# A change to a kernel

A Trainium2 kernel in raw Bass. Each change is traced through the code before it is run; then its result is given, and at the end why.

## The inputs

The reference program's inputs, by name, type and shape:

~~~text
x: float32 [4, 512, 256]
ctx_1024: float32 [4, 512, 256]
g_xattn: float32 [2]
g_ffn: float32 [2]
L0_xattn_W_q: float32 [256, 256]
L0_xattn_W_k: float32 [256, 256]
L0_xattn_W_v: float32 [256, 256]
L0_xattn_W_o: float32 [256, 256]
L0_ffn_scores: float32 [1024, 8]
L0_ffn_expert_weights: float32 [1024, 2]
L0_ffn_expert_indices: int32 [1024, 2]
L0_ffn_w1: float32 [8, 256, 1024]
L0_ffn_w2: float32 [8, 1024, 256]
L0_ffn_bias: float32 [256]
L1_xattn_Wq: float32 [256, 256]
L1_xattn_bq: float32 [256]
L1_xattn_Wk: float32 [256, 256]
L1_xattn_bk: float32 [256]
L1_xattn_Wv: float32 [256, 256]
L1_xattn_bv: float32 [256]
L1_xattn_Wo: float32 [256, 256]
L1_xattn_bo: float32 [256]
L1_ffn_w_gate: float32 [768, 256]
L1_ffn_w_up: float32 [768, 256]
L1_ffn_w_down: float32 [256, 768]
~~~

## The kernel

This version passes the check below. Parts that the changes do not touch are left out, as marked.

~~~python
from contextlib import ExitStack
import numpy as np
import concourse.bass as bass
from concourse import mybir
F32 = mybir.dt.float32
F32R = mybir.dt.float32r
BF16 = mybir.dt.bfloat16
I32 = mybir.dt.int32
I16 = mybir.dt.int16
U16 = mybir.dt.uint16
U32 = mybir.dt.uint32
ALU = mybir.AluOpType
ACT = mybir.ActivationFunctionType
AX = mybir.AxisListType
P = 128
D = 256
KC = D // P
B, S = 4, 512
NT = B * S // P
TB = S // P
H, DK = 16, 16
G = 4
# ... lines 23 to 29 left out
QF = 768
QC = QF // P
# ... lines 32 to 41 left out
PIECES = QC * 2
BANKS = QC * B
SIGS = 2
# ... lines 45 to 48 left out
def build_program(nc, io, out):
    with ExitStack() as ctx:
        def sb(name, shape, dt=F32):
            return ctx.enter_context(nc.sbuf_tensor(name, shape, dt))
        def sem(name):
            return ctx.enter_context(nc.semaphore(name))
        PS = ctx.enter_context(nc.psum_tensor("PS", [P, 8, 512], F32))
        with nc.sbuf_tensor("BIG", [P, 32768], F32) as BIG, nc.sbuf_tensor("KSt", [P, 4 * G * S], BF16) as KSt, \
                nc.sbuf_tensor("Pt", [P, 4096], F32) as Pt, nc.sbuf_tensor("VS", [P, NG, TB, G, DK + 1], F32) as VS, \
                nc.sbuf_tensor("OT", [P, 2, S], F32) as OT, nc.sbuf_tensor("TT", [P, 2, D], F32) as TT, \
                nc.sbuf_tensor("WO", [P, KC, D], F32) as WO:
            pass
        WG = sb("WG", [P, 2, 2, KC, QF], F32R)
# ... lines 62 to 68 stand in the diff
        upper = sb("upper", [P, P])
        ones = sb("ones", [P, P])
        gates = sb("gates", [P, 4])
        tg = sb("tg", [P, 4])
        bias_row = sb("bias_row", [P, D])
        stats = sb("stats", [P, NT, 6])
        mv = sb("mv", [P, NT, 2])
        ve = sb("ve", [P, NT])
        sd = sb("sd", [P, NT])
# ... lines 78 to 97 left out
        before = sb("before", [P, ROUTED, E])
# ... lines 99 to 113 left out
        ws = sb("ws", [P, 3, 3, QC * D // BLOCK])
# ... lines 115 to 118 left out
        W1 = BIG[:, 0:E * KC * FF]
        W2 = BIG[:, E * KC * FF:2 * E * KC * FF]
        QS = BIG[:, 28672:32768].bitcast(BF16).rearrange("p (g h t) -> p g h t", g=NG, h=G)
        KS = KSt[:, :].rearrange("p (g h t) -> p g h t", g=NG, h=G)
        OALL = BIG[:, 24576:28672].rearrange("p (i n) -> p i n", i=NT)
        at = 0
        CT = BIG[:, at:at + 4096].rearrange("p (c t) -> p c t", c=KC); at += 4096
        XNT = BIG[:, at:at + 1024].rearrange("p (c t) -> p c t", c=KC); at += 1024
        PT = BIG[:, at:at + 3072].bitcast(BF16).rearrange("p (j r t) -> p j r t", j=4, r=PARTS); at += 3072
        VBS = BIG[:, at:at + B * TB * H * (DK + 1)].rearrange("p (b t h d) -> p b t h d", b=B, t=TB, h=H); at += B * TB * H * (DK + 1)
        VB_ONES = VBS.rearrange("p b t h d -> p (b t h) d")[:, :, DK:DK + 1]
        RB = BIG[:, at:at + 1024].rearrange("p (j t) -> p j t", j=2); at += 1024
        AW = BIG[:, at:at + 1536].rearrange("p (c n) -> p c n", c=3 * KC); at += 1536
        assert at <= E * KC * FF
        assert E * KC * FF <= 24576 - 3 * QC * D
# ... lines 134 to 136 left out
        XF = BIG[:, 6144:6144 + NT * D].rearrange("p (i n) -> p i n", i=NT)
# ... lines 138 to 218 left out
        xst_ready = sem("xst_ready")
        w1_staged = sem("w1_staged")
        h_done = sem("h_done")
        gelu_done = sem("gelu_done")
        y_done = sem("y_done")
        ys_ready = sem("ys_ready")
        ys_out = [sem(f"ys_out{q}") for q in range(2)]
        gathered = [sem(f"gathered{i}") for i in range(ROUTED)]
        combined = sem("combined")
# ... lines 228 to 234 stand in the diff
        nx_turned = sem("nx_turned")
        nxt_ready = sem("nxt_ready")
# ... lines 237 to 244 stand in the diff
        scales = sem("scales")
        q_magic = sem("q_magic")
        w_scales = sem("w_scales")
        qw_step = sem("qw_step")
        up_int = sem("up_int")
        sig_round = sem("sig_round")
        gate_scaled = sem("gate_scaled")
        o_scaled = sem("o_scaled")
        sig_done = sem("sig_done")
# ... lines 254 to 258 left out
        def moe_buffers():
            return dict(
                xs=k32[:, 0:512].rearrange("p (q n) -> p q n", q=2),
                xst=k32[:, 512:1024].rearrange("p (q n) -> p q n", q=2),
                ys=k32[:, 1024:1536].rearrange("p (q n) -> p q n", q=2),
                w1=Pt[:, :].rearrange("p (q c n) -> p q c n", q=2, c=KC),
                ht=[OT[:, :, :].rearrange("p q t -> p (q t)").rearrange("p (c n) -> p c n", c=FC),
                    VS[:, :, :, :, :].rearrange("p g t h d -> p (g t h d)")[:, 0:FF].rearrange("p (c n) -> p c n", c=FC)],
                got=BIG[:, 24576:28672].rearrange("p (k i n) -> p k i n", k=TOPK, i=ROUTED),
            )
# ... lines 269 to 279 stand in the diff
            )
        def quant_weight(k):
            w = Q["raw"][:, k * QC * D:(k + 1) * QC * D]
            return w, w.rearrange("p (b n) -> p b n", n=BLOCK), QC * D // BLOCK
        M = moe_buffers()
        Q = quant_buffers()
        def bank(i, k=1):
            return PS[:, i:i + k, :].rearrange("p a b -> p (a b)")
        ST = [bank(0, 2), bank(2, 2)]
        PV = bank(6)
        RING = [bank(4), bank(5), bank(7)]
# ... lines 291 to 311 left out
        def qk_bank(c):
            return bank(2 + c)
# ... lines 314 to 327 left out
        def wait(eng, s, value):
            if not isinstance(value, int) or value > 0:
                eng.wait_ge(s, value)
# ... lines 331 to 335 left out
        def over_tiles(eng, body, last=3):
# ... lines 337 to 342 left out
        def piece(ap, i):
            p, c = divmod(2 * i, QC)
            b = ORDER[1][p]
            return ap[:, c:c + 2, b * S:(b + 1) * S]
        def gate_piece(i):
            return piece(Q["gate"], i - 1) if i else gcol[:, 0:1]
        def sig_piece(i):
            return halves(Q["sig"][:, i % SIGS, :]) if i else gcol[:, 1:2]
        def halves(ap):
            return ap.rearrange("p (a n) -> p a n", a=2)
        def whole_piece(i):
            return halves(Q["whole"][:, i % WHOLES, :]) if i else gcol_int[:, 0:1]
        def steps_piece(i):
            return halves(Q["steps"][:, i % STEPS, :]) if i else gcol_steps[:, 0:1]
        def up_piece(i):
            return halves(Q["up"][:, i, :])
        def ups_piece(i):
            return halves(Q["ups"][:, i % UPS, :])
        def pair_banks(j):
# ... lines 362 to 368 stand in the diff
                return range(i - 1, i) if i > 0 else ()
            return range(i - 2, i - 1) if PAIRS_SOON + 1 < i <= PIECES else ()
        GATE_PARTS = PIECES + 1
        def gate_part(t):
            if t < PIECES - 1:
                return piece(Q["gate"], t), pair_banks(t), 2 * t + 2
            half = t - PIECES + 1
# ... lines 376 to 381 stand in the diff
        def tokens(i):
            return Q["gate"][:, :, i * P:(i + 1) * P]
        ORDER = [[0, 1, 2, 3], [2, 3, 0, 1]]
        FFN_A, FFN_B = range(0, 10), range(10, NT)
        FFN_PARTS = {"ffn_a": FFN_A, "ffn_b": FFN_B}
        ACT_B = range(13, NT)
        def x_tiles(some):
            return [x_tile(1, i) for i in some]
        def x_tile(layer, i):
# ... lines 391 to 417 left out
        def _(sp):
# ... lines 419 to 517 left out
            def load_quantised():
                raw = Q["raw"]
                sp.dma_start(raw[:, 0:QC * D].rearrange("p (c n) -> p c n", c=QC),
                             io["w_gate"].rearrange("(c p) n -> p c n", p=P)).then_inc(qw_in, 16)
                sp.dma_start(raw[:, QC * D:2 * QC * D].rearrange("p (c n) -> p c n", c=QC),
                             io["w_up"].rearrange("(c p) n -> p c n", p=P)).then_inc(qw_in, 16)
                sp.dma_start(raw[:, 2 * QC * D:].rearrange("p (c n) -> p c n", c=KC),
# ... lines 525 to 614 left out
        def _(gp):
# ... lines 616 to 637 left out
            def low_part(layer, kind, p, c):
                gp.wait_ge(mid_done, made(layer, kind, p, c) + 1)
                gp.tensor_tensor(part_of(kind, p, c, 2), RB[:, c, :], part_of(kind, p, c, 1), ALU.subtract).then_inc(lo_done, 1)
# ... lines 641 to 677 left out
            def split_max(n, g):
# ... lines 679 to 681 left out
                wait(gp, max_turned, s)
                gp.tensor_tensor(MP[:, :, 0, :], MX[:, q, :, :], zero, ALU.subtract).then_inc(max_link, 1)
                gp.wait_ge(max_link, 3 * s + 1)
                gp.tensor_tensor(MD[:, :, :], MX[:, q, :, :], MP[:, :, 0, :], ALU.subtract).then_inc(max_link, 1)
                gp.wait_ge(max_link, 3 * s + 2)
                gp.tensor_tensor(MP[:, :, 1, :], MD[:, :, :], zero, ALU.subtract).then_inc(max_link, 1)
                gp.wait_ge(max_link, 3 * s + 3)
                gp.tensor_tensor(MP[:, :, 2, :], MD[:, :, :], MP[:, :, 1, :], ALU.subtract).then_inc(max_parts, 1)
# ... lines 690 to 764 left out
            def quantise(k):
# ... lines 766 to 768 left out
                factor = ws[:, k, 2, 0:nb].unsqueeze(2).to_broadcast([P, nb, BLOCK])
                scale = ws[:, k, 1, 0:nb].unsqueeze(2).to_broadcast([P, nb, BLOCK])
                gp.tensor_tensor(wb, wb, factor, ALU.mult).then_inc(qw_step, 1)
                for first, op0, second, op1 in ((MAGIC, ALU.add, 1.0, ALU.mult),
                                                (MAGIC + 7.0, ALU.min, MAGIC - 8.0, ALU.max),
                                                (-MAGIC, ALU.add, 1.0, ALU.mult)):
                    steps += 1
                    gp.wait_ge(qw_step, steps)
                    gp.tensor_scalar(w, w, first, second, op0, op1).then_inc(qw_step, 1)
# ... lines 778 to 789 stand in the diff
                    ap = Q["xt"][:, c, b * S:(b + 1) * S]
                    gp.wait_ge(nx_ready, KC * p + c + 1)
                    gp.tensor_scalar(ap, ap, -MAGIC, 1.0, ALU.add, ALU.mult).then_inc(x_whole, 1)
                    gp.wait_ge(x_whole, KC * (p - 1) + c + 1)
                    gp.tensor_tensor(XL[:, c, b * S:(b + 1) * S], ap, XH[:, c, b * S:(b + 1) * S].bitcast(F32),
# ... lines 795 to 807 stand in the diff
            load_weight(act, 0, 2, awv_in)
            load_context(act, 0, 1)
            load_weight(act, 0, 0, awq_in)
            load_context(act, 0, 2)
            load_context(act, 0, 3)
            act.wait_ge(gp_consts, 4)
            act.activation(table[:, :], zrow[:, 0:1], ACT.Sqrt)
            def norm(name):
                act.wait_ge(ln_var, NORM_NO[name] + 1)
                cols = norm_cols(name)
                act.activation(sd[:, cols], ve[:, cols], ACT.Sqrt).then_inc(ln_sd, 1)
            def high_part(layer, kind, p, c):
                act.wait_ge(qk_done, made(layer, kind, p, c) + 1)
                wait(act, part_out[slot(kind, p, c)], landed(layer, kind, p))
# ... lines 822 to 824 left out
                else:
                    act.activation(part_of(kind, p, c, 0), qk_bank(c), ACT.Copy).then_inc(hi_done, 1)
            def middle_part(layer, kind, p, c):
                act.wait_ge(r_done, made(layer, kind, p, c) + 1)
                act.activation(part_of(kind, p, c, 1), RB[:, c, :], ACT.Copy).then_inc(mid_done, 1)
# ... lines 830 to 834 left out
            def copy_xnt(layer, p, c):
# ... lines 836 to 838 left out
                act.activation(XNT[:, c, :], bank(c), ACT.Copy).then_inc(xnt_evac, 1)
# ... lines 840 to 844 left out
            def take_half(layer, p, half):
                act.wait_ge(v_done, 2 * (B * layer + p) + half + 1)
                act.activation(value_rows(p)[:, 2 * half:2 * half + 2, :, 0:DK].rearrange("p t h d -> p (t h) d"),
                               bank(6).rearrange("p (t d) -> p t d", d=DK), ACT.Copy).then_inc(v_taken, 1)
# ... lines 849 to 960 left out
            def copy_out(s, q):
                act.wait_ge(pv_done, 4 * (s + 1))
                wait(act, ot_turned, s - 1)
                act.activation(OT[:, q, :], PV, ACT.Copy).then_inc(ot_ready, 1)
            def copy_max(n, g, turned):
                act.wait_ge(max_turned, NG * n + g + 1)
                wait(act, max_rows[(g + 2) % NG], 16 * (n + g // 2))
                act.activation(MR[:, g % 2, :], turned[0:PARTS * G, 0:S // 2].bitcast(BF16),
                               ACT.Copy).then_inc(max_copied, 1)
# ... lines 970 to 972 left out
            def attention(layer):
                def batch(n, first, last):
                    for g in range(NG):
                        s = NG * n + g
                        for kc in range(TB):
                            u = 4 * s + kc
                            for half in range(2):
                                act.wait_ge(st_done, 2 * u + half + 1)
                                wait(act, pv_done, u - 1)
                                act.activation(PP[:, 2 * (kc % 2) + half, :, :].rearrange("p h t -> p (h t)"),
                                               ST[half], ACT.Exp, scale=DK ** -0.5).then_inc(exp_done, 1)
                            if kc == 0 and not (first and g == 0):
                                copy_out(s - 1, (g + 1) % 2)
                            if kc == 1 and not (last and g == NG - 1):
                                copy_max(n + (g + 1) // NG, (g + 1) % NG, LAST_MAX if last and g == 2 else TURNED_MAX)
                                load_max_rows(n + (g + 1) // NG, (g + 1) % NG)
                            if last and g >= 2:
# ... lines 990 to 998 stand in the diff
                wait(act, out_done, t - 1)
                act.activation(TT[:, i % 2, :], bank(source)[:, 0:D], ACT.Copy).then_inc(on_evac, 1)
            def write_norm(some):
                for i in some:
                    t = x_tile(1, i)
                    act.activation(XF[:, t, :], X[:, t, :], ACT.Identity, scale=rstd[:, i:i + 1],
                                   bias=shift[:, i:i + 1]).then_inc(xf_act, 1)
# ... lines 1006 to 1013 stand in the diff
                    if layer and i == W0_AT + 2:
                        act.activation(table[:, :], zrow[:, 0:1], ACT.Sqrt)
            prep_first()
            attention(0)
            tail(0)
            def expert_tile(m, q, t):
                if t is None or t + 1 < SLOT_TILES:
                    gelu(m, q, 1, t)
                act.wait_ge(y_done, 2 * m + q + 1)
                act.activation(M["ys"][:, q, :], bank(4 + q)[:, 0:D], ACT.Copy).then_inc(ys_ready, 1)
            def gelu(m, q, ahead, t):
                nq = (q + ahead) % 2
                for half in range(2):
                    act.wait_ge(h_done, 2 * (2 * m + q + ahead) + half + 1)
                    act.activation(M["ht"][nq][:, 4 * half:4 * half + 4, :].rearrange("p c n -> p (c n)"),
                                   bank(2 * nq + half), ACT.Gelu).then_inc(gelu_done, 1)
# ... lines 1030 to 1042 left out
            def copy_nx(p):
                b = ORDER[1][p]
                for c in range(KC):
                    act.wait_ge(nx_turned, KC * p + c + 1)
                    act.activation(Q["xt"][:, c, b * S:(b + 1) * S], bank(p % 2 * 2 + c), ACT.Copy).then_inc(nxt_ready, 1)
# ... lines 1048 to 1057 left out
            for p in range(B):
                b = ORDER[1][p]
                for c in range(KC):
                    ap = Q["xt"][:, c, b * S:(b + 1) * S]
                    act.activation(ap, ap, ACT.Identity, scale=sc[:, F_X:F_X + 1],
                                   bias=magic[:, 0:1]).then_inc(q_magic, 1)
            def copy_gates(some):
                for t in some:
                    to, source, made_by = gate_part(t)
                    act.wait_ge(ug_done, made_by)
# ... lines 1068 to 1079 stand in the diff
            def scale_up(i):
                act.wait_ge(scales, 4)
                wait(act, prod_done, PIECES + 1 + i - UPS + 1 if i >= UPS else 0)
                act.activation(ups_piece(i), up_piece(i) if i < PIECES - 1 else pair_banks(i), ACT.Copy,
                               scale=sc[:, F_U:F_U + 1]).then_inc(up_int, 1)
            act.wait_ge(scales, 2)
            for i in range(PIECES + 2):
                if i <= PIECES:
                    wait(act, prod_done, i - WHOLES + 1)
                    act.activation(whole_piece(i), gate_piece(i), ACT.Copy, scale=sc[:, F_G:F_G + 1]).then_inc(gate_int, 1)
                if i > 0:
                    act.wait_ge(gate_int, i)
                    wait(act, sig_round, i - SIGS)
                    act.activation(sig_piece(i - 1), whole_piece(i - 1), ACT.Sigmoid,
                                   scale=sc[:, S_G:S_G + 1]).then_inc(sig_done, 1)
                for j in pairs_at(i):
                    copy_pair(j)
            act.wait_ge(scales, 3)
            for i in range(PIECES):
                wait(act, prod_done, PIECES + 1 + i - WHOLES + 1 if i >= WHOLES else 0)
# ... lines 1100 to 1105 stand in the diff
                act.activation(token_part(i, 0), tokens(i), ACT.Copy, scale=sc[:, F_O:F_O + 1]).then_inc(o_high, 1)
                act.activation(tokens(i), tokens(i), ACT.Identity, scale=sc[:, F_O:F_O + 1],
                               bias=magic[:, 0:1]).then_inc(o_scaled, 1)
        @block.vector
        def _(dve):
            def route_slots():
                dve.wait_ge(idx_in, 16)
                link(dve, dve.tensor_copy(idxf[:, :, :], idx[:, :, :]))
                for e in range(E):
# ... lines 1115 to 1122 left out
            def route_places():
                dve.wait_ge(tile_sums, ROUTED + 4 + E)
                link(dve, dve.tensor_tensor(rt[2][:, :], upto[:, :], rt[1][:, :], ALU.subtract))
# ... lines 1126 to 1179 left out
            def moe_writes(name):
                for i in NORM_TILES[name]:
                    dve.tensor_scalar(XN_MOE[:, i, :], X[:, i, :], mv[:, i, 0:1], rstd[:, i:i + 1],
                                      ALU.subtract, ALU.mult).then_inc(xn_ready, 1)
# ... lines 1184 to 1195 left out
            def norm_write(to, tile, i):
                return dve.tensor_scalar(to[:, tile, :], X[:, tile, :], mv[:, i, 0:1], rstd[:, i:i + 1],
                                         ALU.subtract, ALU.mult)
            def rest_of(layer, kind, p, c):
                at = made(layer, kind, p, c)
                dve.wait_ge(hi_done, at + 1)
                wait(dve, lo_done, at - 1)
                if layer:
                    dve.scalar_tensor_tensor(RB[:, c, :], qk_bank(c), bias_of(kind, c),
                                             part_of(kind, p, c, 0), ALU.add, ALU.subtract).then_inc(r_done, 1)
                else:
                    dve.tensor_tensor(RB[:, c, :], qk_bank(c), part_of(kind, p, c, 0),
                                      ALU.subtract).then_inc(r_done, 1)
# ... lines 1209 to 1211 left out
            def low_part(layer, kind, p, c):
                dve.wait_ge(mid_done, made(layer, kind, p, c) + 1)
                dve.tensor_tensor(part_of(kind, p, c, 2), RB[:, c, :], part_of(kind, p, c, 1),
                                  ALU.subtract).then_inc(lo_done, 1)
# ... lines 1216 to 1226 left out
            def norm_writes(name, layer, p, tiles):
                for i in tiles:
                    dve.tensor_scalar(normed(layer, p + (i - tiles[0]) // TB)[:, (i - tiles[0]) % TB, :], X[:, i, :],
                                      mv[:, i, 0:1], rstd[:, i:i + 1], ALU.subtract, ALU.mult).then_inc(xn_ready, 1)
# ... lines 1231 to 1325 left out
            def maxima(n, g, some):
                wait(dve, max_parts, NG * n + g - 1)
# ... lines 1328 to 1331 left out
            def normalise(s, n, g, turned):
# ... lines 1333 to 1336 left out
                to = BIG[:, bass.ds(24576 + n * (TB * D), TB * D)].rearrange("p (t n) -> p t n", t=TB)
                dve.tensor_tensor(to[:, :, g * G * DK:(g + 1) * G * DK].rearrange("p t (h d) -> p t h d", h=G),
# ... lines 1339 to 1402 left out
            def update(layer, i, source):
# ... lines 1404 to 1407 left out
                dve.scalar_tensor_tensor(X[:, tile, :], bank(source)[:, 0:D], tg[:, layer:layer + 1], X[:, tile, :],
# ... lines 1409 to 1415 left out
            def stage_w1(m, q, ahead):
                t = 2 * m + q + ahead
                p = (q + ahead) % 2
                wait(dve, h_done, 2 * t - 2)
# ... lines 1420 to 1430 left out
            def slots_turned(m, q, ahead):
                dve.wait_ge(xs_turned, 2 * m + q + ahead + 1)
                dve.tensor_copy(M["xst"][:, (q + ahead) % 2, :],
                                bank(6 + (q + ahead) % 2)[:, 0:D]).then_inc(xst_ready, 1)
# ... lines 1435 to 1457 left out
                link(dve, dve.scalar_tensor_tensor(X[:, i, :], y0, ewt[:, i, 0:1], X[:, i, :], ALU.mult, ALU.add))
                dve.scalar_tensor_tensor(X[:, i, :], y1, ewt[:, i, 1:2], X[:, i, :],
                                         ALU.mult, ALU.add).then_inc(combined, 1)
            prep_second()
            attention(1)
            def col_abs_max(column, first, count):
                return dve.tensor_reduce(cmx[:, column:column + 1],
                                         XF[:, first:first + count, :].rearrange("p i n -> p (i n)"), AX.X, ALU.max,
                                         apply_absolute_value=True)
# ... lines 1467 to 1472 stand in the diff
            late_stats(range(6, 8))
            update_late(8)
            update_late(9)
            dve.wait_ge(x_upd, NT + 10)
            link(dve, late_stats(range(8, 10)))
            root_begin("ffn_a")
            update_late(10)
# ... lines 1480 to 1492 stand in the diff
            norm_var("ffn_b")
            dve.wait_ge(xf_act, 6)
            col_abs_max(0, 8, 6)
            link(dve, norm_rstd("ffn_b"))
            norm_shift("ffn_b")
            for i in range(FFN_B[0], ACT_B[0]):
                norm_write(XF, x_tile(1, i), i).then_inc(xf_dve, 1)
            dve.wait_ge(xf_act, len(FFN_A))
            col_abs_max(1, 14, 2)
# ... lines 1502 to 1506 left out
            spread_max(0, 7)
            link(dve, dve.tensor_scalar(sc[:, S_X:S_X + 1], sc[:, A_MAX:A_MAX + 1], 1.0 / QMAX, TINY, ALU.mult, ALU.max))
            dve.reciprocal(sc[:, F_X:F_X + 1], sc[:, S_X:S_X + 1]).then_inc(scales, 1)
            for p in range(B):
                b = ORDER[1][p]
                for c in range(KC):
                    dve.wait_ge(q_magic, KC * p + c + 1)
                    ap, high = Q["xt"][:, c, b * S:(b + 1) * S], XH[:, c, b * S:(b + 1) * S]
                    dve.tensor_scalar(high, ap, MAGIC, None, ALU.subtract).then_inc(nx_ready, 1)
                    if p == 0:
                        dve.wait_ge(nx_ready, c + 1)
                        dve.scalar_tensor_tensor(XL[:, c, b * S:(b + 1) * S], ap, MAGIC, high.bitcast(F32),
                                                 ALU.subtract, ALU.subtract).then_inc(x_low, 1)
# ... lines 1520 to 1522 left out
            def next_scale(col, unit, s_, f_):
                link(dve, dve.tensor_tensor(sc[:, T0:T0 + 1], sc[:, A_MAX + col:A_MAX + col + 1], unit, ALU.mult))
                link(dve, dve.tensor_scalar(sc[:, s_:s_ + 1], sc[:, T0:T0 + 1], 1.0 / QMAX, TINY, ALU.mult, ALU.max))
                link(dve, dve.reciprocal(sc[:, T1:T1 + 1], sc[:, s_:s_ + 1]))
                return dve.tensor_tensor(sc[:, f_:f_ + 1], sc[:, T1:T1 + 1], unit, ALU.mult)
            def gate_top(t):
                return dve.tensor_reduce(cmx[:, GATE_PARTS + t:GATE_PARTS + t + 1], gate_part(t)[0], AX.XY, ALU.max)
            for t in range(GATE_PARTS):
                dve.wait_ge(ug_copied, t + 1)
# ... lines 1532 to 1537 stand in the diff
            dve.tensor_reduce(gcol[:, 0:1], cmx[:, GATE_PARTS:2 * GATE_PARTS], AX.X, ALU.max)
            spread_max(1, 7)
            next_scale(0, sc[:, S_X:S_X + 1], S_G, F_G).then_inc(scales, 1)
            def pair_max(j):
                if j < PIECES - 1:
                    dve.wait_ge(up_copied, j + 1)
                    src = up_piece(j)
                else:
                    dve.wait_ge(ug_done, 2 * BANKS)
                    src = pair_banks(j)
# ... lines 1548 to 1557 left out
            for i in range(PIECES + 1):
                dve.wait_ge(sig_done, i + 1)
                dve.tensor_scalar(steps_piece(i), sig_piece(i), SIG_STEPS, None, ALU.mult).then_inc(sig_round, 1)
                for j in pairs_at(i):
                    pair_max(j)
                product(i)
            dve.wait_ge(prod_done, PIECES + 1)
            dve.tensor_reduce(cm[:, 0:1], cmx[:, 32:33 + PIECES], AX.X, ALU.max).then_inc(col_max, 1)
            link(dve, pair_max(PIECES - 1))
# ... lines 1567 to 1573 stand in the diff
                    ap = piece(Q["gate"], i)
                    dve.wait_ge(gate_scaled, i + 1)
                    dve.wait_ge(up_int, i + 1)
                    dve.tensor_tensor(ap, whole_piece(i + WHOLES), ups_piece(i), ALU.mult).then_inc(prod_done, 1)
                if i > 0:
                    dve.wait_ge(prod_done, PIECES + 1 + i)
                    last = dve.tensor_reduce(cmx[:, i - 1:i], piece(Q["gate"], i - 1), AX.XY, ALU.max,
                                             apply_absolute_value=True)
            link(dve, last)
            dve.tensor_reduce(cm[:, 0:1], cmx[:, 0:PIECES], AX.X, ALU.max).then_inc(col_max, 1)
            link(dve, dve.tensor_tensor(sc[:, UNIT:UNIT + 1], sc[:, S_2:S_2 + 1], sc[:, S_U:S_U + 1], ALU.mult))
            spread_max(4, 7)
# ... lines 1586 to 1591 stand in the diff
                    dve.scalar_tensor_tensor(token_part(i, 1), tokens(i), MAGIC, token_part(i, 0).bitcast(F32),
                                             ALU.subtract, ALU.subtract).then_inc(o_low, 1)
                if i >= 4:
                    j = i - 4
                    dve.wait_ge(dn_done, j + 1)
                    dve.scalar_tensor_tensor(X[:, j, :], bank(j % 4)[:, 0:D], sc[:, OUT_F:OUT_F + 1], X[:, j, :],
                                             ALU.mult, ALU.add).then_inc(y_final, 1)
        @block.tensor
        def _(pe):
            def keep_busy(count, to):
                for _ in range(count):
                    pe.matmul(to, ones[:, :], ones[:, :], start=True, stop=True)
# ... lines 1604 to 1794 left out
            def turn_x(layer, p, c):
# ... lines 1796 to 1801 left out
                wait(pe, xnt_evac, KC * (n - 1) + c + 1 if n else 0)
                for t in range(TB):
                    last = pe.transpose(bank(c)[:, t * P:(t + 1) * P], normed(layer, p)[:, t, c * P:(c + 1) * P],
                                        identf[:, :])
                last.then_inc(tr_done, 1)
            def key_step(layer, p, c, kc):
                if kc == 0:
                    wait(pe, r_done, made(layer, "k", p, c) - 1)
# ... lines 1810 to 1832 left out
            def value_steps(layer, p, some):
                n = B * layer + p
                for t in some:
                    if t % 2 == 0:
                        wait(pe, v_taken, 2 * n + t // 2)
                    if layer and p == 0:
                        pe.wait_ge(xst_ready, SLOT_TILES)
                    for kc in range(KC):
                        last = pe.matmul(bank(6)[:, (t % 2) * D:(t % 2) * D + D],
# ... lines 1842 to 1845 left out
            def max_scores(n, g, some, max_before=None, out_before=None):
                for i in some:
# ... lines 1848 to 1854 left out
                    else:
                        wait(pe, max_taken, 16 * (NG * n + g) + ring_before(i))
                    pe.matmul(ring(i), QS[0:ROWS, g, h, qc * P:(qc + 1) * P], KS[0:ROWS, g, h, :],
                              start=True, stop=True).then_inc(max_done, 1)
            def turn_max(n, g, ahead, to):
# ... lines 1860 to 1863 left out
                for t in range(TB):
                    last = pe.transpose(to[0:PARTS * G, t * P // 2:(t + 1) * P // 2].bitcast(BF16),
                                        MP[:, t, :, :].rearrange("p r h -> p (r h)"), identb[:, :])
                last.then_inc(max_turned, 1)
            def key_scores(s, n, g, kc, half):
                if kc == 0 and half == 0:
                    pe.wait_ge(max_rows[g], 16 * (n + 1))
                wait(pe, exp_done, 2 * (4 * s + kc) + half - 1)
# ... lines 1872 to 1876 left out
            def values(s, n, g, kc):
                pe.wait_ge(exp_done, 2 * (4 * s + kc) + 2)
                if kc == 0:
                    pe.wait_ge(v_stack[g], 16 * (n + 1))
                    wait(pe, ot_ready, s)
# ... lines 1882 to 1886 left out
            def turn_outputs(s, q, ahead, to):
# ... lines 1888 to 1893 left out
                for t in range(TB):
                    last = pe.transpose(to[:, t * P:(t + 1) * P], OT[:, q, t * P:(t + 1) * P], identf[:, :])
                last.then_inc(ot_turned, 1)
            def attention(layer):
# ... lines 1898 to 1923 left out
                                               s + 1, None if first and g == 0 else s - 1)
                                if kc == 1 and i == 1 and not (last and g == NG - 1):
                                    turn_max(n + (g + 1) // NG, (g + 1) % NG, None if early else s + 2,
                                             LAST_MAX if early else TURNED_MAX)
                            if kc == 2 and not (first and g == 0):
                                turn_outputs(s - 1, (g + 1) % 2, None if early else s + 2,
                                             LAST_OUT if early else TURNED_OUT)
                over_batches(pe, layer, batch)
                n = n0 + B - 1
# ... lines 1933 to 1952 stand in the diff
                t = NT * layer + i
                if i == 0:
                    pe.wait_ge(o_ready, NG * (B * layer + EARLY // TB))
                    pe.wait_ge(max_taken, 16 * NG * B * (layer + 1))
                elif to == 4:
                    pe.wait_ge(on_evac, t)
                elif i >= EARLY + 2:
                    pe.wait_ge(on_evac, t - 1)
                for c in range(KC):
                    last = pe.transpose(bank(to)[:, c * P:(c + 1) * P], OALL[:, i, c * P:(c + 1) * P], identf[:, :])
                last.then_inc(tro_done, 1)
            def project_out(layer, i, to):
# ... lines 1965 to 1973 left out
                for c in range(KC):
                    last = pe.matmul(bank(to)[:, 0:D], TT[:, i % 2, c * P:(c + 1) * P], WO[:, c, :],
                                     start=(c == 0), stop=(c == KC - 1))
                last.then_inc(out_done, 1)
            def tail(layer):
                pe.wait_ge(o_ready, NG * (B * layer + B - 1))
                pe.wait_ge(exp_done, 8 * NG * B * (layer + 1))
                for i in range(EARLY, NT + 1):
                    if i == EARLY + TB:
                        pe.wait_ge(o_ready, NG * B * (layer + 1))
                    if i < NT:
# ... lines 1985 to 1992 stand in the diff
            keep_busy(11, bank(7)[:, 0:P])
            prep_first()
            attention(0)
            tail(0)
            def turn_slots(m, q, ahead):
                p = (q + ahead) % 2
                pe.wait_ge(xs_in[p], 16 * (m + (q + ahead) // 2 + 1))
                wait(pe, xst_ready, 2 * m + q + ahead - 1)
                for c in range(KC):
                    last = pe.transpose(bank(6 + p)[:, c * P:(c + 1) * P], M["xs"][:, p, c * P:(c + 1) * P], identf[:, :])
                last.then_inc(xs_turned, 1)
            def hidden(m, q, ahead):
# ... lines 2005 to 2008 left out
                for half in range(2):
                    wait(pe, gelu_done, 2 * t + half - 3)
                    for f in range(FC // 2):
                        for c in range(KC):
                            last = pe.matmul(bank(2 * p + half)[:, f * P:(f + 1) * P],
# ... lines 2014 to 2016 left out
            def expert_tile(m, q, t):
# ... lines 2018 to 2024 left out
                wait(pe, ys_ready, n - 1)
                for c in range(FC):
                    last = pe.matmul(bank(4 + q)[:, 0:D], M["ht"][q][:, c, :],
# ... lines 2028 to 2030 left out
            keep_busy(14, bank(0)[:, 0:P])
# ... lines 2032 to 2047 left out
            def turn_nx(p, act_ones, dve_ones):
                pe.wait_ge(xf_act, act_ones)
                wait(pe, xf_dve, dve_ones)
                for c in range(KC):
                    wait(pe, nxt_ready, KC * (p - 2) + c + 1 if p > 1 else 0)
                    for t in range(TB):
                        last = pe.transpose(bank(p % 2 * 2 + c)[:, t * P:(t + 1) * P],
                                            XF[:, TB * ORDER[1][p] + t, c * P:(c + 1) * P], identf[:, :])
                    last.then_inc(nx_turned, 1)
            pe.wait_ge(on_evac, 2 * NT)
            turn_nx(0, TB, 0)
            pe.wait_ge(x_upd, 2 * NT - 2)
            turn_nx(1, 2 * TB, 0)
            turn_nx(2, len(FFN_A), 2)
            turn_nx(3, len(FFN_A) + len(ACT_B), len(FFN_B) - len(ACT_B))
            def spread_max(r, column, to):
                pe.wait_ge(col_max, r + 1)
                pe.matmul(bank(to)[:, 0:P], cm[:, column:column + 1].to_broadcast([P, P]), identf[:, :],
# ... lines 2066 to 2072 stand in the diff
                b = ORDER[1][p]
                if k >= 4 and k % 2 == 0:
                    if k < BANKS + 2:
                        pe.wait_ge(ug_copied, k // 2 - 1)
                    elif k == BANKS + 2:
                        pe.wait_ge(ug_copied, GATE_PARTS)
# ... lines 2079 to 2085 stand in the diff
                    for r in range(2):
                        pe.matmul(bank(k % 4), WG[:, r, w, kc, c * P:(c + 1) * P], XH[:, kc, b * S:(b + 1) * S],
                                  start=(kc == 0 and r == 0), stop=False)
                for kc in range(KC):
                    if k < BANKS and c == 0:
                        if p == 0:
                            pe.wait_ge(x_low, kc + 1)
                        else:
                            pe.wait_ge(x_low_late, KC * (p - 1) + kc + 1)
                    last = pe.matmul(bank(k % 4), WG[:, 0, w, kc, c * P:(c + 1) * P], XL[:, kc, b * S:(b + 1) * S],
                                     start=False, stop=(kc == KC - 1))
# ... lines 2097 to 2120 stand in the diff
                                     start=False, stop=(c == QC - 1))
                last.then_inc(dn_done, 1)
_NAMES = ("x", "ctx_t", "gates", "attn_w", "attn_bqk", "attn_bvo", "expert_indices", "expert_weights", "moe_bias", "w1", "w2",
          "w_gate", "w_up", "w_down")
def layout(inputs):
    a = {k: np.ascontiguousarray(v) for k, v in inputs.items()}
    def by_step(w):
        return np.ascontiguousarray(w.reshape(w.shape[:-1] + (NG, G, DK)).swapaxes(-1, -2)).reshape(w.shape)
    def by_partition(w):
# ... lines 2130 to 2163 left out
~~~

## The check

Each version is built for the chip and then run in the instruction-level simulator with its race detector on. The run must end, and the outputs must be finite and agree with the reference within bounds. A version can fail by a data race, a semaphore race, a deadlock, NaN or inf, wrong values, a read of memory that it has not written, or a refusal by the build. The simulator fills memory that was never written with NaN and refuses most reads of bytes that still belong to an earlier tile.

## Change 1, to the kernel above

~~~diff
--- before.py
+++ after.py
@@ -62,7 +62,7 @@
         sb("over_weights", [P, 32768 - 4 * KC * QF])
         XH = sb("XH", [P, KC, B * S], F32R)
         XL = sb("XL", [P, KC, B * S], F32R)
-        late = sb("late", [P, QC * D + 1024 * SIGS])
+        late = sb("late", [P, 1024 * SIGS])
         X = sb("X", [P, NT, D])
         identf = sb("identf", [P, P])
         identb = sb("identb", [P, P], BF16)
@@ -228,7 +228,8 @@
         qw_in = sem("qw_in")
         qw_ready = sem("qw_ready")
         qwt_turned = sem("qwt_turned")
-        qwt_ready = sem("qwt_ready")
+        w_high = sem("w_high")
+        w_low = sem("w_low")
         col_max = sem("col_max")
         max_spread = sem("max_spread")
         nx_ready = sem("nx_ready")
@@ -237,8 +238,6 @@
         ug_done = sem("ug_done")
         ug_copied = sem("ug_copied")
         up_copied = sem("up_copied")
-        qw_split = sem("qw_split")
-        split_step = sem("split_step")
         x_low = sem("x_low")
         x_low_late = sem("x_low_late")
         x_whole = sem("x_whole")
@@ -269,11 +268,10 @@
         def quant_buffers():
             return dict(
                 raw=BIG[:, 24576 - 3 * QC * D:24576],
-                wt=[BIG[:, 28672:28672 + QC * D], BIG[:, 30208:30208 + QC * D], late[:, 0:QC * D]],
                 up=BIG[:, 18432:18432 + 1024 * (PIECES - 1)].rearrange("p (q n) -> p q n", q=PIECES - 1),
                 gate=BIG[:, 6144:18432].rearrange("p (c t) -> p c t", c=QC),
                 xt=BIG[:, 24576:28672].rearrange("p (c t) -> p c t", c=KC),
-                sig=late[:, QC * D:QC * D + 1024 * SIGS].rearrange("p (q n) -> p q n", q=SIGS),
+                sig=late[:, :].rearrange("p (q n) -> p q n", q=SIGS),
                 whole=BIG[:, 29696:29696 + 512 * WHOLES].bitcast(I16).rearrange("p (q n) -> p q n", q=WHOLES),
                 steps=BIG[:, 31744:31744 + 512 * STEPS].bitcast(U16).rearrange("p (q n) -> p q n", q=STEPS),
                 ups=KSt[:, :].bitcast(I16).rearrange("p (q n) -> p q n", q=UPS),
@@ -362,7 +360,8 @@
             return PS[:, 2 * (j % 2):2 * (j % 2) + 2, :]
         assert QC % 2 == 0 and PIECES == BANKS // 2
         W0_AT = 2 * TB + 2
-        W2_AT = BANKS * 3 // 4
+        W0_TURNS = [W0_AT, W0_AT + 1, W0_AT + 3]
+        W2_AT = BANKS + 8
         PAIRS_SOON = 3
         def pairs_at(i):
             if i <= PAIRS_SOON:
@@ -376,6 +375,11 @@
             return piece(Q["gate"], PIECES - 1)[:, half:half + 1, :], pair_banks(PIECES - 1)[:, half:half + 1, :], BANKS - 1 + half
         OUT_RING = 4
         WD = [XL[:, :, :].rearrange("p c t -> p (c t)")[:, r * QC * D:(r + 1) * QC * D] for r in range(2)]
+        def weight_part(k, a, r):
+            whole = WD[r] if k == 2 else WG[:, r, k, :, :].rearrange("p c n -> p (c n)")
+            return whole[:, a * 512:a * 512 + 512]
+        def weight_bank(k, a):
+            return bank(4 + a if k else 6 + a % 2)
         def token_part(i, r):
             at = (i % OUT_RING * 2 + r) * QC * P
             return WG[:, :, :, :, :].rearrange("p r k c n -> p (r k c n)")[:, at:at + QC * P].rearrange("p (c t) -> p c t", c=QC)
@@ -778,12 +782,6 @@
                 steps += 1
                 gp.wait_ge(qw_step, steps)
                 gp.tensor_tensor(wb, wb, scale, ALU.mult).then_inc(qw_ready, 1)
-            def split_weight(k):
-                high, low = WD if k == 2 else [WG[:, r, k, :, :].rearrange("p c n -> p (c n)") for r in range(2)]
-                gp.wait_ge(qwt_ready, 3 * k + 3)
-                gp.tensor_scalar(high, Q["wt"][k], 1.0, 1.0, ALU.mult, ALU.mult).then_inc(split_step, 1)
-                gp.wait_ge(split_step, k + 1)
-                gp.tensor_tensor(low, Q["wt"][k], high.bitcast(F32), ALU.subtract).then_inc(qw_split, 1)
             def split_x(p):
                 b = ORDER[1][p]
                 for c in range(KC):
@@ -795,13 +793,9 @@
                                      ALU.subtract).then_inc(x_low_late, 1)
             quantise(0)
             quantise(1)
-            split_weight(0)
             for p in range(1, B):
                 split_x(p)
             quantise(2)
-            split_weight(1)
-            gp.wait_ge(ug_done, 2 * BANKS)
-            split_weight(2)
         @block.scalar
         def _(act):
             load_first_context(act, 0)
@@ -990,9 +984,9 @@
                                 copy_turned(layer, TB * (g - 2) + kc, 4)
                 over_batches(act, layer, batch)
                 copy_out(NG * B * (layer + 1) - 1, 1)
-            def copy_weight(k, a, source):
+            def high_weight(k, a):
                 act.wait_ge(qwt_turned, 3 * k + a + 1)
-                act.activation(Q["wt"][k][:, a * 512:a * 512 + 512], bank(source), ACT.Copy).then_inc(qwt_ready, 1)
+                act.activation(weight_part(k, a, 0), weight_bank(k, a), ACT.Copy).then_inc(w_high, 1)
             def copy_turned(layer, i, source):
                 t = NT * layer + i
                 act.wait_ge(tro_done, t + 1)
@@ -1006,8 +1000,8 @@
             def tail(layer):
                 for i in range(EARLY, NT):
                     copy_turned(layer, i, i % 2)
-                    if layer and W0_AT <= i < W0_AT + 3:
-                        copy_weight(0, i - W0_AT, 6 + (i - W0_AT) % 2)
+                    if layer and i in W0_TURNS:
+                        high_weight(0, W0_TURNS.index(i))
                     if layer and i >= NT - 3:
                         act.wait_ge(ln_rstd, 1)
                         write_norm(FFN_A[2 * (i - NT + 3):2 * (i - NT + 3) + 2])
@@ -1068,12 +1062,9 @@
                     act.activation(to, source, ACT.Copy).then_inc(ug_copied, 1)
             copy_gates(range(2))
             for a in range(3):
-                copy_weight(1, a, 4 + a)
+                high_weight(1, a)
             act.activation(table[:, :], magic[:, 0:1], ACT.Sigmoid)
-            copy_gates(range(2, W2_AT // 2))
-            for a in range(3):
-                copy_weight(2, a, 4 + a)
-            copy_gates(range(W2_AT // 2, GATE_PARTS))
+            copy_gates(range(2, GATE_PARTS))
             def copy_pair(j):
                 act.wait_ge(ug_done, BANKS + 2 * j + 2)
                 act.activation(up_piece(j), pair_banks(j), ACT.Copy).then_inc(up_copied, 1)
@@ -1100,6 +1091,8 @@
                 act.activation(whole_piece(i + WHOLES), piece(Q["gate"], i), ACT.Copy,
                                scale=sc[:, F_2:F_2 + 1]).then_inc(gate_scaled, 1)
                 scale_up(i)
+            for a in range(3):
+                high_weight(2, a)
             act.wait_ge(scales, 5)
             for i in range(NT):
                 wait(act, dn_done, i - OUT_RING + 1)
@@ -1467,6 +1460,10 @@
             def spread_max(r, source):
                 dve.wait_ge(max_spread, r + 1)
                 link(dve, dve.tensor_reduce(sc[:, A_MAX:A_MAX + 1], bank(source)[:, 0:P], AX.X, ALU.max))
+            def low_weight(k, a):
+                dve.wait_ge(w_high, 3 * k + a + 1)
+                dve.tensor_tensor(weight_part(k, a, 1), weight_bank(k, a), weight_part(k, a, 0).bitcast(F32),
+                                  ALU.subtract).then_inc(w_low, 1)
             def update_late(i):
                 update(1, i, 2 + i % 4)
             dve.wait_ge(x_upd, NT + 8)
@@ -1480,13 +1477,16 @@
             root_end("ffn_a")
             norm_shift("ffn_a")
             update_late(11)
+            low_weight(0, 0)
             dve.wait_ge(x_upd, NT + 12)
             late_stats(range(10, 12))
             update_late(12)
+            low_weight(0, 1)
             update_late(13)
             dve.wait_ge(x_upd, NT + 14)
             late_stats(range(12, 14))
             update_late(14)
+            low_weight(0, 2)
             update_late(15)
             dve.wait_ge(x_upd, 2 * NT)
             link(dve, late_stats(range(14, NT)))
@@ -1532,6 +1532,8 @@
                 last = gate_max(t)
                 if t < GATE_PARTS - 1:
                     gate_top(t)
+                if 2 <= t < 5:
+                    low_weight(1, t - 2)
             link(dve, last)
             dve.tensor_reduce(cm[:, 0:1], cmx[:, 0:GATE_PARTS], AX.X, ALU.max).then_inc(col_max, 1)
             link(dve, gate_top(GATE_PARTS - 1))
@@ -1567,7 +1569,7 @@
             dve.tensor_reduce(cm[:, 1:2], cmx[:, 0:PIECES], AX.X, ALU.max).then_inc(col_max, 1)
             spread_max(2, 7)
             next_scale(0, sc[:, S_G:S_G + 1], S_2, F_2).then_inc(scales, 1)
-            spread_max(3, 6)
+            spread_max(3, 0)
             next_scale(0, sc[:, S_X:S_X + 1], S_U, F_U).then_inc(scales, 1)
             for i in range(PIECES + 1):
                 if i < PIECES:
@@ -1586,6 +1588,8 @@
             next_scale(0, sc[:, UNIT:UNIT + 1], S_O, F_O).then_inc(scales, 1)
             link(dve, dve.scalar_tensor_tensor(sc[:, OUT_F:OUT_F + 1], sc[:, S_O:S_O + 1], -1.0, tg[:, 3:4],
                                                ALU.mult, ALU.mult))
+            for a in range(3):
+                low_weight(2, a)
             for i in range(NT + 4):
                 if i < NT:
                     dve.wait_ge(o_scaled, i + 1)
@@ -1933,20 +1937,20 @@
                 s = NG * n + NG - 1
                 values(s, n, NG - 1, TB - 1)
                 project_out(layer, EARLY - 1, 5)
-            def turn_weight(k, a, to):
+            def turn_weight(k, a):
                 if a == 0:
                     pe.wait_ge(qw_ready, k + 1)
                 if k == 0:
                     pe.wait_ge(o_ready, 2 * NG * B)
-                    wait(pe, qwt_ready, a - 1)
+                    wait(pe, w_low, a - 1)
                 else:
                     pe.wait_ge(x_upd, 2 * NT)
-                    pe.wait_ge(qwt_ready, 3 * k)
+                    pe.wait_ge(w_low, 3 * k)
                 chunks = QC if k < 2 else KC
                 w = Q["raw"][:, k * QC * D:(k + 1) * QC * D].rearrange("p (c n) -> p c n", c=chunks)
                 for n in range(4 * a, 4 * a + 4):
                     ci, co = n // chunks, n % chunks
-                    last = pe.transpose(bank(to)[:, n % 4 * P:(n % 4 + 1) * P],
+                    last = pe.transpose(weight_bank(k, a)[:, n % 4 * P:(n % 4 + 1) * P],
                                         w[:, co, ci * P:(ci + 1) * P], identf[:, :])
                 last.then_inc(qwt_turned, 1)
             def turn_tile(layer, i, to):
@@ -1985,8 +1989,8 @@
                         turn_tile(layer, i, i % 2)
                     if i > EARLY:
                         project_out(layer, i - 1, 2 + (i - 1) % 4)
-                    if layer and W0_AT <= i < W0_AT + 3:
-                        turn_weight(0, i - W0_AT, 6 + (i - W0_AT) % 2)
+                    if layer and i in W0_TURNS:
+                        turn_weight(0, W0_TURNS.index(i))
                     if i == EARLY:
                         turn_outputs(NG * B * (layer + 1) - 1, 1, None, LAST_OUT)
             pe.wait_ge(gp_consts, 3)
@@ -2066,7 +2070,7 @@
                           start=True, stop=True).then_inc(max_spread, 1)
             spread_max(0, 0, 7)
             for a in range(3):
-                turn_weight(1, a, 4 + a)
+                turn_weight(1, a)
             pe.wait_ge(nxt_ready, KC * B)
             for k in range(2 * BANKS):
                 c, p, w = k % QC, k // QC % B, k // BANKS
@@ -2079,7 +2083,8 @@
                     else:
                         pe.wait_ge(up_copied, (k - BANKS) // 2 - 1)
                 if k % BANKS == 0:
-                    pe.wait_ge(qw_split, w + 1)
+                    pe.wait_ge(w_high, 3 * w + 3)
+                    pe.wait_ge(w_low, 3 * w + 3)
                 for kc in range(KC):
                     if k < BANKS and c == 0:
                         pe.wait_ge(nx_ready, KC * p + kc + 1)
@@ -2097,24 +2102,28 @@
                 last.then_inc(ug_done, 1)
                 if k == W2_AT - 1:
                     for a in range(3):
-                        turn_weight(2, a, 4 + a)
+                        turn_weight(2, a)
                 if k == BANKS:
                     spread_max(1, 0, 7)
             spread_max(2, 0, 7)
-            spread_max(3, 1, 6)
+            spread_max(3, 1, 0)
             pe.wait_ge(prod_done, 2 * PIECES - 2)
-            keep_busy(20, bank(5)[:, 0:P])
+            keep_busy(28, bank(1)[:, 0:P])
             spread_max(4, 0, 7)
-            keep_busy(4, bank(5)[:, 0:P])
-            pe.wait_ge(qw_split, 3)
+            keep_busy(8, bank(1)[:, 0:P])
+            pe.wait_ge(w_high, 9)
             for i in range(NT):
                 pe.wait_ge(o_high, i + 1)
                 if i >= 4:
                     pe.wait_ge(y_final, i - 3)
                 for c in range(QC):
-                    for r in range(2):
-                        pe.matmul(bank(i % 4)[:, 0:D], token_part(i, 0)[:, c, :], WD[r][:, c * D:(c + 1) * D],
-                                  start=(c == 0 and r == 0), stop=False)
+                    pe.matmul(bank(i % 4)[:, 0:D], token_part(i, 0)[:, c, :], WD[0][:, c * D:(c + 1) * D],
+                              start=(c == 0), stop=False)
+                if i == 0:
+                    pe.wait_ge(w_low, 9)
+                for c in range(QC):
+                    pe.matmul(bank(i % 4)[:, 0:D], token_part(i, 0)[:, c, :], WD[1][:, c * D:(c + 1) * D],
+                              start=False, stop=False)
                 pe.wait_ge(o_low, i + 1)
                 for c in range(QC):
                     last = pe.matmul(bank(i % 4)[:, 0:D], token_part(i, 1)[:, c, :], WD[0][:, c * D:(c + 1) * D],
~~~

### Trace

1. The diff in order.
- `late` shrinks from `QC * D + 1024 * SIGS` to `1024 * SIGS` columns.
- Semaphores: `qwt_ready`, `qw_split` and `split_step` go; `w_high` and `w_low` come.
- `quant_buffers` drops `wt`, and `sig` becomes all of `late`.
- `W0_TURNS` = [10, 11, 13] and `W2_AT` = 24 + 8 = 32, since `TB` = 4 and `BANKS` = 24.
- `weight_part` gives 512-column parts of WG, or of WD inside XL. `weight_bank` gives banks 6, 7, 6 for k = 0 and 4, 5, 6 otherwise.
- GpSimd loses `split_weight` and its `ug_done` wait.
- ACT writes the high part straight from PSUM; the third weight comes after the `scale_up` loop.
- DVE gains `low_weight` at nine places, and `spread_max(3, ...)` moves from bank 6 to bank 0.
- PE: `turn_weight` waits on `w_low`, `keep_busy` moves to bank 1, and the output matmuls are split around `w_low` 9.

2. Turns of weight 0. At i = 10, 11 and 13 PE writes banks 6, 7 and 6. The third needs `wait(pe, w_low, a - 1)` = 1. Can this stall? DVE runs `low_weight(0, 0)` after `update_late(11)`, whose projection PE issues at i = 12, before i = 13. ACT raises `w_high` to 1 at i = 10. The chain advances. The `w_low` 1 comes after both readers of bank 6, because DVE itself waited for `w_high` 1.

3. Weight 1. PE waits `x_upd` 32 and `w_low` 3, then writes banks 4, 5 and 6. ACT copies them after `copy_gates(range(2))`. DVE reads them at t = 2, 3 and 4 after `w_high` 4, 5 and 6. At k = 24 PE wants both counts at 6, and the gate copies that DVE waits for at t = 2..4 need only early gate matmuls. No cycle.

4. Weight 2 turns after k = 31. Does `up` overwrite `raw` first? With QC * D = 1536, `raw` is BIG 19968..24576 and its third part is 23040..24576. `up_piece(4)` is 22528..23552, the first to touch it. ACT writes it only after `ug_done` 24 + 8 + 2 = 34, and PE issues the turns between `ug_done` 32 and 33. The Trainium skill's TensorE page says matmuls complete in program order, so the read precedes that write. Pieces 0..3 end at 22528, in raw parts already turned.

5. Banks 4..6 now hold weight 2 from k = 31 until DVE's `low_weight(2, a)`. Spread 3 goes to bank 0 and `keep_busy` to bank 1. Is ACT's `copy_pair(10)` from banks 0 and 1 finished? `pairs_at(12)` gives j = 10, and `pair_max(10)` waits `up_copied` 11 before DVE raises `col_max` to 3, which PE awaits for spread 2. Spread 3 waits for `col_max` 4. The last pair is in banks 2 and 3, untouched. Closed by `dve.wait_ge(up_copied, j + 1)`.

6. WD lies in XL columns 0..3072. ACT writes it after `scales` 3, which follows `max_spread` 3, raised by PE behind all gate and up matmuls. The last XL reader is therefore done. ACT writes the three parts before waiting for `scales` 5, and DVE raises that before its own `w_high` waits, so there is no circular wait. PE reads WD[0] after `w_high` 9 and WD[1] after `w_low` 9.

7. Operands: ACT reads fp32 PSUM and writes F32R. DVE subtracts with one PSUM input and one SBUF input. The one-PSUM-input limit for VectorE is kept.

8. Now the allocation. BIG, KSt, Pt, VS, OT, TT and WO are allocated in an inner `with ... : pass`, so their space is released, yet kernel code continues to use them. WG, `over_weights`, XH, XL and `late` are then laid over that space. Does the new overlay still cover it?
- The old names in fp32 columns: BIG 32768; KSt 4 * 4 * 512 bf16 = 4096; Pt 4096; VS 4 * 4 * 4 * 17 = 1088 (NG = 4, from D = NG * G * DK); OT 2 * 512 = 1024; TT 512; WO 512. Sum 44096.
- The overlay before: WG 6144 + over_weights 26624 + XH 4096 + XL 4096 + late 3584 = 44544. It covers the sum with 448 columns spare.
- The overlay after: 32768 + 8192 + 2048 = 43008. It is 1088 columns short.

9. The next allocation is `X = sb("X", [P, NT, D])`, starting at column 43008 of the region. OT covers 42048..43072, TT 43072..43584 and WO 43584..44096. So X[:, 0, 0:64] is the tail of OT, TT is X columns 64..576 (tiles 0..2), and WO is X columns 576..1088 (tiles 2..4). The printed allocations between the block and `X` contain nothing else to pad it.

10. Are these lifetimes apart? X is the residual: `update` reads and writes `X[:, tile, :]` in both layers, and MoE combination and the final store use it too. TT is written by `act.activation(TT[:, i % 2, :], ...)`, which waits only for `tro_done` and `out_done`, neither of which orders it after DVE's latest updates of X. WO is read by `project_out` matmuls while DVE updates tiles 2..4. OT is written by `copy_out` throughout attention. None of these waits was written for X, and the input loads of X and WO also meet in the same bytes.

11. Could the semaphores order them accidentally? For ACT's TT copy of tile 2 in layer 0, the wait is `out_done` 1, while DVE's update of tile 0 follows that same `out_done`; ACT and DVE are then released by the same PE progress and nothing relates the two. The load lines and the body of `update` are partly omitted, but the printed writes suffice. Values would be destroyed too, as TT overwrites residual tiles 0..2.

12. Weighing: the semaphore and bank rearrangement closes; the shortened `late` does not. The overlap is present on every schedule. The race detector is expected to report unordered accesses to X against WO, OT or TT before output values are compared. Wrong values are the second possibility, and an omitted size assertion a third. The forecast is a data race.

Verdict before the run: it fails with a data race (chance of passing: 5 in 100).

### Result

The version read memory that it had not written, or went out of bounds.

~~~text
RuntimeError: Attempt to read data for sbuf tensor X (id: 18) accessed memory that's potentially conflicting with
  - OT (line 58, 
~~~

## Trying a fix

Steps 8 and 9 found this fault: the message names X and, before its text is cut, OT (line 58), the first pair of step 9. A repair must return the missing 1088 columns ahead of X; reserving them under VS leaves `late` exactly over OT, TT and WO.

~~~diff
--- before.py
+++ after.py
@@ -63,4 +63,5 @@
         XH = sb("XH", [P, KC, B * S], F32R)
         XL = sb("XL", [P, KC, B * S], F32R)
+        sb("over_values", [P, NG * TB * G * (DK + 1)])
         late = sb("late", [P, 1024 * SIGS])
         X = sb("X", [P, NT, D])
~~~

The overlay becomes 43008 + 1088 = 44096 columns, the exact sum of the old names, so X starts past WO. That is 448 columns below the kernel that passed, so space suffices. `sig` now covers OT, TT and WO; before it already covered part of OT and all of the other two, long after their attention use. The main risk is an ordering fault in the moved weight turns that this early refusal hid. Chance of passing: 86 in 100.

The patched version passed the check.

The run confirms that 1088 more columns ahead of `X` end the refusal, and that the hidden ordering fault feared in the forecast did not show. The patched version was not run on a chip. It cures the fault: `X` starts at column 44096, where `WO` ends. The change's moves of weights and banks all stay, but part of the space saved by shrinking `late` is given up.

## Why change 1 failed

The rule comes from the check's description and the message: most reads of bytes that still belong to another tensor are refused. Shared columns alone are not refused: in the kernel that passed, `late` already lay over `OT`, `TT` and `WO`, and it is used after them. `X` is in use at the same time as they are. Before the change, the wider `late` kept `X` clear of `OT`, `TT` and `WO`, whose space the `pass` block had released.

A chip would be harmed (not run): `copy_out` writes `OT` and `act.activation(TT[:, i % 2, :], ...)` writes `TT` over the residual that `update` reads and rewrites.

The trace in hindsight. Steps 8 to 10 reached the cause, and their column sums recount correctly. Step 12 chose the wrong detector: "The race detector is expected to report unordered accesses to X against WO, OT or TT before output values are compared."

It weighed a race, wrong values and a size assertion, and not the refusal stated in the check: "refuses most reads of bytes that still belong to an earlier tile". Step 9 had already found that `X[:, 0, 0:64]` is the tail of `OT`, a separately named allocation with its own lifetime, which fits that refusal. Once `OT` has been written over columns that `X` still needs, a read of `X` finds bytes of another tensor even where a semaphore orders the two engines, so the search for ordering in step 11 could not rule the refusal out.

The wrong values of steps 11 and 12 would be a consequence of the same overlap, not a second fault, and the patched version does not have it. The weight and bank steps 2 to 6 agree with the patched version, which keeps all those moves and passed.

To carry over. When a buffer shrinks that also pads an overlay over released but still used tensors, add up both layouts in columns and see whether the next live tensor now starts inside them. If it does, and both are in use over the same part of the run, weigh the refusal over the bytes' owner as well as a race report.
